# A change to a kernel

A Trainium2 kernel in Tile. Each change is traced through the code before it is run; then its result is given, and at the end why.

## The inputs

From the reference program:

~~~python
kernel_name = 'mk_decoder_postln_d2_seqx_r8_086ed8'
~~~

The reference program's inputs, by name, type and shape:

~~~text
x: float32 [32, 56, 128]
ctx_1024: float32 [32, 1500, 128]
L0_attn_wq: float32 [128, 128]
L0_attn_bq: float32 [128]
L0_attn_wk: float32 [128, 128]
L0_attn_bk: float32 [128]
L0_attn_wv: float32 [128, 128]
L0_attn_bv: float32 [128]
L0_attn_wo: float32 [128, 128]
L0_attn_bo: float32 [128]
L0_xattn_Wk: float32 [128, 128]
L0_xattn_Wv: float32 [128, 128]
L0_xattn_bv: float32 [128]
L0_xattn_Wq: float32 [128, 128]
L0_xattn_bq: float32 [128]
L0_xattn_Wo: float32 [128, 128]
L0_xattn_bo: float32 [128]
L0_ffn_w_up: float32 [8, 512, 128]
L0_ffn_w_down: float32 [8, 128, 512]
L0_ffn_b_up: float32 [8, 512]
L0_ffn_b_down: float32 [8, 128]
L0_ffn_w_router: float32 [8, 128]
L1_attn_ln_g: float32 [128]
L1_attn_ln_b: float32 [128]
L1_attn_mix_w: float32 [128, 1, 3]
L1_attn_mix_b: float32 [128]
L1_attn_Wi: float32 [128, 128]
L1_attn_bi: float32 [128]
L1_attn_Wsin: float32 [128, 32]
L1_attn_bsin: float32 [32]
L1_attn_Wd: float32 [128, 32]
L1_attn_bd: float32 [32]
L1_attn_Wsel: float32 [128, 32]
L1_attn_bsel: float32 [32]
L1_attn_Wso: float32 [32, 128]
L1_attn_bso: float32 [128]
L1_attn_Wg: float32 [128, 128]
L1_attn_bg: float32 [128]
L1_attn_Wout: float32 [128, 128]
L1_attn_bout: float32 [128]
L1_xattn_ln_gamma: float32 [128]
L1_xattn_ln_beta: float32 [128]
L1_xattn_w_q: float32 [128, 1024]
L1_xattn_w_kv: float32 [128, 2048]
L1_xattn_w_out: float32 [1024, 128]
L1_xattn_b_out: float32 [128]
L1_xattn_gate: float32 [1]
L1_ffn_shared_gate: float32 [256, 128]
L1_ffn_shared_up: float32 [256, 128]
L1_ffn_shared_down: float32 [128, 256]
L1_ffn_gate_w: float32 [8, 128, 256]
L1_ffn_up_w: float32 [8, 128, 256]
L1_ffn_down_w: float32 [8, 256, 128]
L1_ffn_router_w: float32 [8, 128]
L1_ffn_routing_bias: float32 [8]
~~~

## The kernel

This version passes the check below. Parts that the changes do not touch are left out, as marked.

~~~python
import math
from contextlib import ExitStack
import concourse.bass as bass
import concourse.tile as tile
from concourse import mybir
from concourse.masks import make_identity
from concourse._compat import with_exitstack
F32 = mybir.dt.float32
AF = mybir.ActivationFunctionType
ALU = mybir.AluOpType
AX = mybir.AxisListType
B, S, D, SK = 32, 56, 128, 1500
TP = 2 * S
NPAIR = B // 2
NJ = 2
G = 2 * NJ
T = NJ * TP
GROUPS = [[0], [1]] + [[p, p + 1] for p in range(2, NPAIR, 2)]
NG = len(GROUPS)
H0, DH0, WIN = 16, 8, 32
H1, DH1 = 16, 64
E = 8
U0, U1 = 512, 256
SD = 32
PK, CK = 125, 12
PSPLIT = 112
NS, CS = 3, 4
EPS = 1e-5
NEG = -1.0e30
SQ = [
    "wq0", "wk0", "wv0", "wo0", "xq0", "xk0", "xv0", "xo0", "wi1", "wg1", "wout1",
]
C_SIN = len(SQ) * D
C_DEC = C_SIN + SD
C_SEL = C_DEC + SD
C_R0 = C_SEL + SD
C_R1 = C_R0 + E
N_SQ = C_R1 + E
VEC = [
    "bq0", "bk0", "bv0", "xbq0", "xbv0", "lng1", "lnb1", "mixb1", "mw0", "mw1", "mw2",
    "bi1", "bg1", "bso1", "xg1", "xb1",
]
C_BUP = len(VEC)
N_VEC = C_BUP + E * U0 // D
SVEC = ["bsin1", "bdec1", "bsel1"]
ROW = ["bo0", "xbo0", "bout1", "xbo1"]
C_RB = len(ROW) * D
C_GATE = C_RB + E
N_ROW = C_GATE + 1
CYCLE = 1 / 2400
MATMUL_MIN, TRANSPOSE = 0.23, 0.145
PRE_US, POST_US, PAIR_US = 74.0, 31.0, 80.5
PROJECT_US = 3.6
BLOCKS = ((0, 512), (512, 384))
# ... lines 55 to 74 left out
):
    nc = tc.nc
    PSUM = bass.MemoryType.PSUM
    P = 128
    NQ = H1 * S
    const = ctx.enter_context(tc.tile_pool(name="const", bufs=1))
    p_s = ctx.enter_context(tc.tile_pool(name="p_s", bufs=3, space=PSUM))
    p_v = ctx.enter_context(tc.tile_pool(name="p_v", bufs=2, space=PSUM))
    p_t = ctx.enter_context(tc.tile_pool(name="p_t", bufs=1, space=PSUM))
    p_f = ctx.enter_context(tc.tile_pool(name="p_f", bufs=2, space=PSUM))
    dram = ctx.enter_context(tc.tile_pool(name="dram", bufs=1, space=bass.MemoryType.DRAM))
    place = {"aside": None}
    def bank(pool, tag):
        if pool is p_f and place["aside"]:
            pool, tag = p_s, "s"
        return pool.tile([P, 512], F32, tag=tag, name=tag)
    class Aside:
        def __init__(self, parts, thread):
            self.parts, self.thread = [[t, 0] for t in parts], thread
            self.slots, self.turn = {}, {}
        def tile(self, shape, tag, bufs):
            n = math.prod(shape[1:])
            if tag not in self.slots:
                self.slots[tag], self.turn[tag] = [], 0
                for _ in range(bufs):
                    part = next(p for p in self.parts if p[1] + n <= p[0].shape[1])
                    assert part is not self.parts[-1] or self.thread.over
                    self.slots[tag].append(part[0][:, part[1] : part[1] + n])
                    part[1] += n
            t = self.slots[tag][self.turn[tag]]
            self.turn[tag] = (self.turn[tag] + 1) % len(self.slots[tag])
            t = t[: shape[0]]
            if len(shape) == 3:
                t = t.rearrange("p (a b) -> p a b", a=shape[1])
            return t
    class Shelf:
        def __init__(self, name, bufs):
            self.pool, self.bufs = ctx.enter_context(tc.tile_pool(name=name, bufs=bufs)), bufs
        def tile(self, shape, dtype, tag, name, bufs=None):
            if place["aside"]:
                return place["aside"].tile(shape, tag, bufs or self.bufs)
            return self.pool.tile(shape, dtype, tag=tag, name=name, bufs=bufs or self.bufs)
    clock = {"pe": 0.0}
    def mm(ps, lhsT, rhs, start=True, stop=True):
        nc.tensor.matmul(ps, lhsT=lhsT, rhs=rhs, start=start, stop=stop)
        n = math.prod(rhs.shape[1:])
        k, m = lhsT.shape[0], math.prod(lhsT.shape[1:])
        part = 0.5 if k <= 32 else 0.25 if m <= 32 else 0.5 if m <= 64 else 1.0
        clock["pe"] += part * max(4 * n * CYCLE + 0.016, MATMUL_MIN)
    def tr(ps, in_):
        k = in_.shape[0]
        nc.tensor.transpose(ps, in_, ident[:k, :k])
        clock["pe"] += TRANSPOSE
    ident = const.tile([P, P], F32, name="ident")
    make_identity(nc, ident)
    sq = const.tile([P, N_SQ], F32, name="sq")
    nc.sync.dma_start(sq[:, : 4 * D], sq_w[:, : 4 * D])
    vec = const.tile([P, N_VEC], F32, name="vec")
    nc.sync.dma_start(vec, vecs)
    row = const.tile([P, N_ROW], F32, name="row")
    nc.sync.dma_start(row, rows.to_broadcast([P, N_ROW]))
    svec = const.tile([SD, len(SVEC)], F32, name="svec")
    nc.sync.dma_start(svec, svecs)
    wso = const.tile([SD, D], F32, name="wso")
    nc.sync.dma_start(wso, wso1)
    bdn = const.tile([E, D], F32, name="bdn")
    nc.sync.dma_start(bdn, bdn0)
    w_sh = const.tile([P, 3 * U1], F32, name="w_sh")
    m1 = const.tile([P, H1, D], F32, name="m1")
    n1 = const.tile([P, H1, D], F32, name="n1")
    cxN = [const.tile([PK, CK, D + 1], F32, name=f"cxN{i}") for i in range(2)]
    amN = [const.tile([PK, CK, D + 1], F32, name=f"amN{i}") for i in range(2)]
    amT = const.tile([P, CK * PK], F32, name="amT")
    for t in (*cxN, *amN):
        nc.gpsimd.memset(t[:, :, D : D + 1], 1.0)
    memT = [dram.tile([P, CK * PK], F32, tag=f"memT{b}", name=f"memT{b}") for b in range(B)]
    qo = [const.tile([P, 2, NQ], F32, name=f"qo{i}") for i in range(3)]
    qpad0 = const.tile([P, G, 64], F32, name="qpad")
    nc.gpsimd.memset(qpad0, 0.0)
    hp0 = const.tile([P, G, S + 2], F32, name="hp")
    nc.gpsimd.memset(hp0, 0.0)
    def load_context(t, b):
        rows_of = mem[b].rearrange("(p c) d -> p c d", p=PK)
        for lo, hi in ((0, PSPLIT), (PSPLIT, PK)):
            nc.sync.dma_start(t[lo:hi, :, :D], rows_of[lo:hi])
    def sqw(name):
        i = SQ.index(name)
        return sq[:, i * D : (i + 1) * D]
    def vcol(name):
        i = VEC.index(name)
        return vec[:, i : i + 1]
    def rowb(name):
        i = ROW.index(name)
        return row[:TP, i * D : (i + 1) * D]
    hmask = const.tile([P, H0], F32, name="hmask")
    nc.gpsimd.memset(hmask, 1.0)
    nc.gpsimd.affine_select(
        out=hmask, in_=hmask, compare_op=ALU.is_ge, fill=0.0, base=0,
        pattern=[[-DH0, H0]], channel_multiplier=1,
    )
    nc.gpsimd.affine_select(
        out=hmask, in_=hmask, compare_op=ALU.is_ge, fill=0.0, base=DH0 - 1,
        pattern=[[DH0, H0]], channel_multiplier=-1,
    )
    hmask4 = const.tile([P, 4], F32, name="hmask4")
    nc.vector.tensor_reduce(hmask4, hmask.rearrange("p (g r) -> p r g", g=4), AX.X, ALU.max)
    vmask = const.tile([P, 4, 32], F32, name="vmask")
    nc.gpsimd.memset(vmask, 1.0)
    for base, sign, op in ((0, 1, ALU.is_ge), (DH0 - 1, -1, ALU.is_ge)):
        nc.gpsimd.affine_select(
            out=vmask, in_=vmask, compare_op=op, fill=0.0, base=base,
            pattern=[[-sign * DH0, 4], [sign, 32]], channel_multiplier=0,
        )
    wmask = const.tile([TP, TP], F32, name="wmask")
    nc.gpsimd.memset(wmask, 0.0)
    for base, step, mult in ((WIN, -1, 1), (WIN, 1, -1)):
        nc.gpsimd.affine_select(
            out=wmask, in_=wmask, compare_op=ALU.is_ge, fill=NEG, base=base,
            pattern=[[step, TP]], channel_multiplier=mult,
        )
    nc.gpsimd.affine_select(
        out=wmask[:, :S], in_=wmask[:, :S], compare_op=ALU.is_ge, fill=NEG,
        base=S - 1, pattern=[[0, S]], channel_multiplier=-1,
    )
    nc.gpsimd.affine_select(
        out=wmask[:, S:], in_=wmask[:, S:], compare_op=ALU.is_ge, fill=NEG,
        base=-S, pattern=[[0, S]], channel_multiplier=1,
    )
    eid = const.tile([TP, NJ, E], F32, name="eid")
    nc.gpsimd.iota(
        eid, pattern=[[0, NJ], [1, E]], base=0, channel_multiplier=0,
        allow_small_or_imprecise_dtypes=True,
    )
    eid_far = const.tile([TP, NJ, E], F32, name="eid_far")
    nc.gpsimd.tensor_scalar(eid_far, eid, float(E), None, ALU.add)
    mhalf = const.tile([P, 1], F32, name="mhalf")
    nc.gpsimd.memset(mhalf, -0.5)
    tgate = const.tile([P, 1], F32, name="tgate")
    nc.scalar.activation(tgate, row[:, C_GATE : C_GATE + 1], AF.Tanh)
    gbias = const.tile([TP, D], F32, name="gbias")
    nc.gpsimd.tensor_scalar(gbias, rowb("xbo1"), tgate[:TP], None, ALU.mult)
    hbg = const.tile([P, 1], F32, name="hbg")
    nc.gpsimd.tensor_scalar(hbg, vcol("bg1"), 0.5, None, ALU.mult)
    hsv = const.tile([SD, len(SVEC)], F32, name="hsv")
    nc.gpsimd.tensor_scalar(hsv, svec, 0.5, None, ALU.mult)
    hwso = const.tile([SD, D], F32, name="hwso")
    nc.gpsimd.tensor_scalar(hwso, wso, 0.5, None, ALU.mult)
    def fold_heads(hw):
        for dst, a, b, sc in ((m1, 0, 1, DH1**-0.5), (n1, 2, 3, 1.0)):
            for q in range(2):
                for par in range(2):
                    ps = bank(p_v, "v")
                    r0 = par * DH1
                    for i in range(4):
                        mm(
                            ps[:, i * D : (i + 1) * D],
                            hw[r0 : r0 + DH1, a, 4 * q + i, :],
                            hw[r0 : r0 + DH1, b, 4 * q + i, :],
# ... lines 233 to 238 left out
    sbig = ctx.enter_context(tc.tile_pool(name="sbig", bufs=1))
    mid = Shelf("mid", 1)
    work = Shelf("work", 2)
    tiny = Shelf("tiny", 4)
    wst = ctx.enter_context(tc.tile_pool(name="wst", bufs=2))
    def here(tile, tag):
        return place["aside"].tile(tile.shape, tag, 1) if place["aside"] else tile
    def contexts_0():
        return amN if place["aside"] else cxN
    def wide_tile(tag, n=T, bufs=1):
        return work.tile([P, T], F32, tag=tag, name=tag, bufs=bufs)[:, :n]
    def tok_tile(tag, bufs=2):
        return work.tile([TP, D], F32, tag=tag, name=tag, bufs=bufs)
    def big_tile(i):
        return mid.tile([P, H0 * TP], F32, tag=f"big{i}", name=f"big{i}")
    def hidden_tile():
        return mid.tile([P, U0 // D, T], F32, tag="hT", name="hT", bufs=2)
    def pair(t, j):
        return t[:, j * TP : (j + 1) * TP]
    def linear(lhsT, rhs, n, m=P):
        ps = bank(p_f, "f")
        mm(ps[:m, :n], lhsT, rhs)
        return ps[:m, :n]
    def affine(out, in_, bias, scale=1.0):
        nc.scalar.activation(out, in_, AF.Identity, bias=bias, scale=scale)
    def transposed(tiles):
        ps = bank(p_f, "f")
        for j, t in enumerate(tiles):
            tr(pair(ps, j), t)
        return ps[:, : len(tiles) * TP]
    def to_features(tiles, tag):
        t = wide_tile(tag)[:, : len(tiles) * TP]
        nc.vector.tensor_copy(t, transposed(tiles))
        return t
    def moments(r):
        st = tiny.tile([TP, 6], F32, tag="st", name="st")
        nc.vector.bn_stats(st, r)
        mv = tiny.tile([TP, 2], F32, tag="mv", name="mv")
        nc.vector.bn_aggr(mv, st)
        return mv
    def scaled(r, mv, mul, add, tag, bufs=2):
        rs = tiny.tile([TP, 1], F32, tag="rs", name="rs")
        nc.gpsimd.tensor_scalar(rs, mv[:, 1:2], mul, add, ALU.mult, ALU.add)
        nc.gpsimd.tensor_tensor(rs, rs, mhalf[:TP], ALU.pow)
        y = tok_tile(tag, bufs)
        nc.vector.tensor_scalar(y, r, mv[:, 0:1], rs, ALU.subtract, ALU.mult)
        return y
    def normalize(r, tag, bufs=2):
        return scaled(r, moments(r), 1.0, EPS, tag, bufs)
    def normalize_twice(r, tag, bufs=2):
        mv = moments(r)
        h = scaled(r, mv, 1.0 + EPS, EPS * EPS, "h")
        return scaled(r, mv, 1.0, EPS, tag, bufs), h
    def plus(a, b, tag="r"):
        r = tok_tile(tag)
        nc.vector.tensor_tensor(r, a, b, ALU.add)
        return r
    def ahead(a, b, tag="res", bufs=2):
        r = tok_tile(tag, bufs)
        nc.gpsimd.tensor_tensor(r, a, b, ALU.add)
        return r
    obias = const.tile([TP, D], F32, name="obias")
    nc.vector.tensor_tensor(
        obias, linear(vcol("bv0").to_broadcast([P, TP]), sqw("wo0"), D, TP), rowb("bo0"), ALU.add
    )
    HOP, NORM, LOAD = 2.5, 6.0, 14.0
    def self_attention(xs):
        nj, nt = len(xs), len(xs) * TP
        xT = to_features(xs, "xT")
        res = [ahead(t, obias) for t in xs]
        yield HOP
        qT, kT, oT = wide_tile("qT0", nt), wide_tile("kT0", nt), wide_tile("oT0", nt)
        affine(qT, linear(sqw("wq0"), xT, nt), vcol("bq0"))
        yield 0
        affine(kT, linear(sqw("wk0"), xT, nt), vcol("bk0"))
        yield 0
        vs, kbs = [], []
        for j in range(nj):
            v = hidden_tile().rearrange("p u t -> p (u t)")[:TP, : H0 * 32]
            v = v.rearrange("p (h f) -> p h f", h=H0)
            nc.vector.tensor_tensor(
                v.rearrange("p (i r) f -> p i r f", i=4),
                linear(pair(xT, j), sqw("wv0"), D, TP)
                .rearrange("p (i f) -> p i f", i=4).unsqueeze(2).to_broadcast([TP, 4, 4, 32]),
                vmask[:TP].unsqueeze(1).to_broadcast([TP, 4, 4, 32]),
                ALU.mult,
            )
            kb = mid.tile([P, 4, TP], F32, tag="kb", name="kb", bufs=2)
            nc.gpsimd.tensor_tensor(
                kb,
                pair(kT, j).unsqueeze(1).to_broadcast([P, 4, TP]),
                hmask4.unsqueeze(2).to_broadcast([P, 4, TP]),
                ALU.mult,
            )
            vs.append(v)
            kbs.append(kb)
            yield HOP
        w = 4 * TP
        for j in range(nj):
            s = big_tile(0)[:TP]
            s3 = s.rearrange("p (h k) -> p h k", h=H0)
            mx = tiny.tile([TP, H0], F32, tag="mx16", name="mx16")
            for i0 in (0, 2):
                pss = []
                for i in (i0, i0 + 1):
                    r = slice(32 * i, 32 * i + 32)
                    ps = bank(p_f, "f")
                    mm(ps[:TP, :w], pair(qT, j)[r], kbs[j][r].rearrange("p h k -> p (h k)"))
                    pss.append(ps)
                for i, ps in zip((i0, i0 + 1), pss):
                    c = slice(4 * i, 4 * i + 4)
                    nc.vector.scalar_tensor_tensor(
                        s3[:, c, :],
                        ps[:TP, :w].rearrange("p (h k) -> p h k", h=4),
                        DH0**-0.5,
                        wmask.unsqueeze(1).to_broadcast([TP, 4, TP]),
                        ALU.mult, ALU.add,
                    )
                    nc.vector.tensor_reduce(mx[:, c], s3[:, c, :], AX.X, ALU.max)
                    nc.vector.tensor_tensor(
                        s3[:, c, :], s3[:, c, :],
                        mx[:, c].unsqueeze(2).to_broadcast([TP, 4, TP]), ALU.subtract,
                    )
                    nc.scalar.activation(
                        s[:, i * w : (i + 1) * w], s[:, i * w : (i + 1) * w], AF.Exp
                    )
                yield 0
            yield 2.5
            st = big_tile(1)[:TP]
            st3 = st.rearrange("p (h q) -> p h q", h=H0)
            for i in range(4):
                ps = bank(p_f, "f")
                for h in range(4):
                    tr(ps[:TP, h * TP : (h + 1) * TP], s3[:, 4 * i + h, :])
                nc.scalar.copy(st[:, i * w : (i + 1) * w], ps[:TP, :w])
                yield 0
            yield HOP
            pz = bank(p_f, "f")
            for r in range(4):
                for i in range(4):
                    mm(
                        pz[32 * i : 32 * i + 32, :TP], vmask[:TP, r, :], st3[:, 4 * i + r, :],
                        start=(r == 0), stop=(r == 3),
                    )
            po = bank(p_f, "f")
            for r in range(4):
                for i in range(4):
                    mm(
                        po[32 * i : 32 * i + 32, :TP], vs[j][:, 4 * i + r, :],
                        st3[:, 4 * i + r, :], start=(r == 0), stop=(r == 3),
                    )
            rz = work.tile([P, TP], F32, tag="o0", name="o0", bufs=1)
            nc.vector.reciprocal(rz, pz[:, :TP])
            nc.vector.tensor_tensor(pair(oT, j), po[:, :TP], rz, ALU.mult)
            yield HOP
        ys = []
        for j in range(nj):
            ys.append(normalize(plus(linear(pair(oT, j), sqw("wo0"), D, TP), res[j]), "y"))
            yield 0
        yield NORM
        return ys
    def load_x0(pp):
        cxN = contexts_0()
        for i in range(2):
            b = 2 * pp + i
            load_context(cxN[i], b)
    def cross_attention_0(xs, g):
        nj, nt, nb = len(xs), len(xs) * TP, 2 * len(xs)
        cxN, qpad = contexts_0(), here(qpad0, "qpad")[:, :nb]
        xT = to_features(xs, "xT")
        res = [ahead(t, rowb("xbo0")) for t in xs]
        yield HOP
        qp, oT, vT = wide_tile("qT0", nt), wide_tile("oT0", nt), wide_tile("kT0", nt)
        affine(qp, linear(sqw("xq0"), xT, nt), vcol("xbq0"))
        yield HOP
        nc.scalar.mul(
            qpad[:, :, :S],
            linear(sqw("xk0"), qp, nt).rearrange("p (b s) -> p b s", b=nb),
            1.0 / math.sqrt(D),
        )
        w = CS * PK
        for p in range(nj):
            cxT = [big_tile(i) for i in range(2)]
            for i in range(2):
                for k in range(NS):
                    ps = bank(p_f, "f")
                    for c in range(CS):
                        tr(ps[:, c * PK : (c + 1) * PK], cxN[i][:, k * CS + c, :D])
                    copy = nc.vector.tensor_copy if k == 1 else nc.scalar.copy
                    copy(cxT[i][:, k * w : (k + 1) * w], ps[:, :w])
                    yield 0
                nc.sync.dma_start(memT[2 * GROUPS[g][p] + i], cxT[i][:, : CK * PK])
            yield 0.4
            pr = cxT[0]
            mx = tiny.tile([P, NS], F32, tag="mx", name="mx")
            for k in range(NS):
                ps = bank(p_f, "f")
                for i in range(2):
                    mm(
                        ps[64 * i : 64 * i + 64, :w], qpad[:, 2 * p + i, :],
                        cxT[i][:, k * w : (k + 1) * w],
                    )
                nc.scalar.copy(pr[:, k * w : (k + 1) * w], ps[:, :w])
                nc.vector.tensor_reduce(
                    mx[:, k : k + 1], pr[:, k * w : (k + 1) * w], AX.X, ALU.max
                )
                yield 0
            nm = tiny.tile([P, 1], F32, tag="nm", name="nm")
            nc.vector.tensor_reduce(nm, mx, AX.X, ALU.max, negate=True)
            for k in range(NS):
                nc.scalar.activation(
                    pr[:, k * w : (k + 1) * w], pr[:, k * w : (k + 1) * w], AF.Exp, bias=nm
                )
            yield 5.0
            pt = cxT[1][:PK, : CK * P].rearrange("p (c q) -> p c q", c=CK)
            for k in range(NS):
                ps = bank(p_f, "f")
                for c in range(CS):
                    lo = (k * CS + c) * PK
                    tr(ps[:PK, c * P : (c + 1) * P], pr[:, lo : lo + PK])
                copy = nc.scalar.copy if k == 1 else nc.vector.tensor_copy
                copy(
                    pt[:, k * CS : (k + 1) * CS, :],
                    ps[:PK].rearrange("p (c q) -> p c q", c=CS),
                )
                yield 0
            yield 0.8
            po = bank(p_f, "f")
            for c in range(CK):
                for i in range(2):
                    mm(
                        po[64 * i : 64 * i + 64, : D + 1], pt[:, c, 64 * i : 64 * i + 64],
                        cxN[i][:, c, :], start=(c == 0), stop=(c == CK - 1),
                    )
            rz = tiny.tile([P, 1], F32, tag="rz", name="rz")
            nc.vector.reciprocal(rz, po[:, D : D + 1])
            o = work.tile([P, D], F32, tag="ao0", name="ao0")
            nc.scalar.activation(o, po[:, :D], AF.Copy, scale=rz)
            if p + 1 < nj:
                load_x0(GROUPS[g][p + 1])
            elif 1 < g < NG - 1:
                load_x0(GROUPS[g + 1][0])
            yield 2.5
            ps = bank(p_f, "f")
            tr(ps[:, :P], o)
            nc.vector.tensor_copy(
                pair(oT, p).rearrange("p (b s) -> p b s", b=2),
                ps[:, :P].rearrange("p (b s) -> p b s", b=2)[:, :, :S],
            )
            yield LOAD if p + 1 < nj else HOP
        affine(vT, linear(sqw("xv0"), oT, nt), vcol("xbv0"))
        yield HOP
        ys = []
        for j in range(nj):
            ys.append(normalize(plus(linear(pair(vT, j), sqw("xo0"), D, TP), res[j]), "y"))
            yield 0
        yield NORM
        return ys
    def top2(lg):
        nj = lg.shape[1]
        def col(tag):
            return tiny.tile([TP, nj], F32, tag=tag, name=tag, bufs=2)
        def all_(tag):
            return tiny.tile([TP, nj, E], F32, tag=tag, name=tag, bufs=2)
        def wide_of(c):
            return c.unsqueeze(2).to_broadcast([TP, nj, E])
        picks = []
        for n in range(2):
            m = col(f"m{n}")
            nc.vector.tensor_reduce(m, lg, AX.X, ALU.max)
            eq = all_("eq")
            nc.vector.tensor_tensor(eq, lg, wide_of(m), ALU.is_equal)
            nc.vector.scalar_tensor_tensor(eq, eq, -float(E), eid_far[:, :nj], ALU.mult, ALU.add)
            first = col("first")
            nc.vector.tensor_reduce(first, eq, AX.X, ALU.min)
            hot = all_(f"hot{n}")
            nc.vector.tensor_tensor(hot, eid[:, :nj], wide_of(first), ALU.is_equal)
            if n == 0:
                rest = all_("rest")
                nc.vector.scalar_tensor_tensor(rest, hot, NEG, lg, ALU.mult, ALU.add)
                lg = rest
            picks.append((m, hot))
        return picks
    def mix(picks, weights):
        nj = weights[0].shape[1]
        w = tiny.tile([TP, nj, E], F32, tag="wmix", name="wmix", bufs=2)
        t = tiny.tile([TP, nj, E], F32, tag="wtmp", name="wtmp", bufs=2)
        for dst, (_, hot), p in zip((w, t), picks, weights):
            nc.vector.tensor_tensor(dst, hot, p.unsqueeze(2).to_broadcast([TP, nj, E]), ALU.mult)
        nc.vector.tensor_tensor(w, w, t, ALU.add)
        return w
    def router(xT, c0, nj=NJ):
        ps = bank(p_f, "f")
        for j in range(nj):
            mm(ps[:TP, j * E : (j + 1) * E], pair(xT, j), sq[:, c0 : c0 + E])
        return ps[:TP, : nj * E].rearrange("p (j e) -> p j e", j=nj)
    def down(hT, w, nu, j):
        ps = bank(p_f, "f")
        for u in range(nu):
            mm(
                ps[:TP, :D], pair(hT[:, u, :], j), w[:, u * D : (u + 1) * D],
                start=(u == 0), stop=(u == nu - 1),
            )
        return ps[:TP, :D]
    def experts_0(xs):
        nj, nt = len(xs), len(xs) * TP
        nu = U0 // D
        def weights(e):
            wu = wst.tile([P, U0], F32, tag="w0", name="wu0", bufs=4)
            nc.sync.dma_start(wu, wup0[:, e * U0 : (e + 1) * U0])
            wd = wst.tile([P, U0], F32, tag="w0", name="wd0", bufs=4)
            nc.sync.dma_start(wd, wdn0[:, e * U0 : (e + 1) * U0])
            return wu, wd
        ws = weights(0)
        xT = to_features(xs, "xT")
        yield HOP
        lg = tiny.tile([TP, nj, E], F32, tag="lg", name="lg", bufs=2)
        nc.vector.tensor_copy(lg, router(xT, C_R0, nj))
        picks = top2(lg)
        p1 = tiny.tile([TP, nj], F32, tag="p1", name="p1", bufs=2)
        p2 = tiny.tile([TP, nj], F32, tag="p2", name="p2", bufs=2)
        nc.vector.tensor_tensor(p2, picks[1][0], picks[0][0], ALU.subtract)
        nc.scalar.activation(p2, p2, AF.Exp)
        nc.vector.tensor_scalar_add(p1, p2, 1.0)
        nc.vector.reciprocal(p1, p1)
        nc.vector.tensor_tensor(p2, p2, p1, ALU.mult)
        w = mix(picks, (p1, p2))
# ... lines 566 to 568 left out
        for e in range(E + 1):
            last = (ws, hT)
            if e < E:
                if e > 0:
                    ws = nxt
                if e + 1 < E:
                    nxt = weights(e + 1)
                hT = hidden_tile()[:, :, :nt]
                for u in range(nu):
                    nc.scalar.activation(
                        hT[:, u, :], linear(ws[0][:, u * D : (u + 1) * D], xT, nt), AF.Gelu,
                        bias=vec[:, C_BUP + e * nu + u : C_BUP + e * nu + u + 1],
                    )
                    yield 0
            if e == 0:
                wT = work.tile([E, T], F32, tag="wT", name="wT", bufs=1)[:, :nt]
                ps = bank(p_f, "f")
                for j in range(nj):
                    tr(pair(ps[:E], j), w[:, j, :])
                nc.vector.tensor_copy(wT, ps[:E, :nt])
                yield HOP
                for j in range(nj):
                    acc.append(plus(linear(pair(wT, j), bdn, D, TP), xs[j], "acc"))
            else:
                for j in range(nj):
                    nc.vector.scalar_tensor_tensor(
                        acc[j], down(last[1], last[0][1], nu, j),
                        w[:, j, e - 1 : e], acc[j], ALU.mult, ALU.add,
                    )
                    yield 0
        return acc
    def recurrent_mixer(both):
        nj, nt, nb = len(both), len(both) * TP, 2 * len(both)
        hp = hp0[:, :nb]
        res, hs = [], [h for _, h in both]
        for t, _ in both:
            r = tok_tile("res")
            nc.vector.scalar_tensor_tensor(r, t, 2.0, rowb("bout1"), ALU.mult, ALU.add)
            res.append(r)
        yield NORM
        affine(
            hp[:, :, 1 : S + 1], transposed(hs).rearrange("p (b s) -> p b s", b=nb),
            vcol("lnb1"), vcol("lng1"),
        )
        mT = wide_tile("xT", nt)
        m3 = mT.rearrange("p (b s) -> p b s", b=nb)
        nc.vector.tensor_scalar(
            m3, hp[:, :, 0:S], vcol("mw0"), vcol("mixb1"), ALU.mult, ALU.add
        )
        for k in (1, 2):
            nc.vector.scalar_tensor_tensor(
                m3, hp[:, :, k : k + S], vcol(f"mw{k}"), m3, ALU.mult, ALU.add
            )
        yield 2.8
        small = big_tile(0)[:SD]
        def state_in(c0, scale, bias, i):
            t = small[:, i * nt : (i + 1) * nt]
            nc.scalar.activation(
                t, linear(sq[:, c0 : c0 + SD], mT, nt, SD), AF.Tanh, bias=bias[:, i : i + 1],
                scale=scale,
            )
            return t
# ... lines 631 to 635 left out
        yield 0
        u, g = wide_tile("kT0", nt), wide_tile("qT0", nt)
        nc.scalar.activation(u, linear(sqw("wi1"), mT, nt), AF.Tanh, bias=vcol("bi1"))
        new = small[:, 3 * nt : 4 * nt]
        nc.vector.tensor_scalar(new, dec, -0.5, 0.5, ALU.mult, ALU.add)
        nc.vector.tensor_tensor(new, new, xst, ALU.mult)
        nc.vector.tensor_scalar(dec, dec, 0.5, 0.5, ALU.mult, ALU.add)
        nc.vector.memset(dec.rearrange("p (b s) -> p b s", b=nb)[:, :, 0:1], 0.0)
        sta = xst
        nc.vector.tensor_tensor_scan(sta, dec, new, 0.0, ALU.mult, ALU.add)
        nc.vector.scalar_tensor_tensor(sta, sel, 1.0, sta, ALU.add, ALU.mult)
        yield 0
        nc.scalar.activation(g, linear(sqw("wg1"), mT, nt), AF.Tanh, bias=hbg, scale=0.5)
        yield 2.5
        z = wide_tile("oT0", nt)
        nc.vector.scalar_tensor_tensor(
            z, linear(hwso, sta, nt), vcol("bso1"), u, ALU.add, ALU.subtract
        )
        nc.vector.scalar_tensor_tensor(z, g, 1.0, z, ALU.add, ALU.mult)
        nc.vector.scalar_tensor_tensor(z, z, 0.5, u, ALU.mult, ALU.add)
        yield 2.2
        ys = []
        for j in range(nj):
            ys.append(
                normalize_twice(plus(linear(pair(z, j), sqw("wout1"), D, TP), res[j]), "y")
            )
            yield 0
# ... lines 663 to 665 left out
    def query_input(both, g):
        nt = len(both) * TP
        for pp, (t, _) in zip(GROUPS[g], both):
            res1[pp] = ahead(t, gbias, "res1", 4)
        hs = [h for _, h in both]
        xT = wide_tile("xT", nt)
        affine(xT, transposed(hs), vcol("xb1"), vcol("xg1"))
        return xT
    def queries_1(xT, g):
        pairs = GROUPS[g]
        nt, nb = len(pairs) * TP, 2 * len(pairs)
        while not projected(pairs[-1] - 3):
            yield None
        for i in range(H1 // 2):
            ps = bank(p_f, "f")
            for k in range(2):
                mm(ps[:, k * nt : (k + 1) * nt], m1[:, 2 * i + k, :], xT)
            src = ps[:, : 2 * nt].rearrange("p (h b s) -> p b h s", h=2, b=nb)
            for j, pp in enumerate(pairs):
                dst = qo[pp % 3][:, :, 2 * i * S : (2 * i + 2) * S]
                copy = nc.scalar.copy if j else nc.vector.tensor_copy
                copy(
                    dst.rearrange("p b (h s) -> p b h s", h=2),
                    src[:, 2 * j : 2 * j + 2],
# ... lines 690 to 692 left out
    def projected(pp):
        return pp < 0 or pp in done
    def experts_1(xs):
        nu, nj = U1 // D, len(xs)
        n = nj * TP
        def weights(e):
            t = wst.tile([P, 3 * U1], F32, tag="w1", name="w1", bufs=3)
            for i, w in enumerate((gate1, up1, down1)):
                nc.sync.dma_start(t[:, i * U1 : (i + 1) * U1], w[:, e * U1 : (e + 1) * U1])
            return t
        xT = to_features(xs, "pxT")
        yield HOP
        lg = tiny.tile([TP, nj, E], F32, tag="lg", name="lg", bufs=2)
        nc.vector.tensor_tensor(
            lg, router(xT, C_R1, nj),
            row[:TP, C_RB : C_RB + E].unsqueeze(1).to_broadcast([TP, nj, E]), ALU.add,
        )
        nc.scalar.activation(lg, lg, AF.Exp, scale=-1.0)
        nc.vector.tensor_scalar_add(lg, lg, 1.0)
        nc.vector.reciprocal(lg, lg)
        picks = top2(lg)
        p1 = tiny.tile([TP, nj], F32, tag="p1", name="p1", bufs=2)
        p2 = tiny.tile([TP, nj], F32, tag="p2", name="p2", bufs=2)
        nc.vector.tensor_tensor(p2, picks[0][0], picks[1][0], ALU.add)
        nc.vector.reciprocal(p2, p2)
        nc.vector.tensor_scalar_mul(p2, p2, 0.5)
        nc.vector.tensor_tensor(p1, picks[0][0], p2, ALU.mult)
# ... lines 720 to 724 left out
        for e in range(E + 2):
            last = (ws, hT)
            if e <= E:
# ... lines 728 to 731 left out
                hT = mid.tile([P, nu, T], F32, tag="h1", name="h1", bufs=2)[:, :, :n]
                pg, pu = bank(p_f, "f"), bank(p_f, "f")
                for ps, lo in ((pg, 0), (pu, U1)):
                    for u in range(nu):
                        c = lo + u * D
                        mm(ps[:, u * n : (u + 1) * n], ws[:, c : c + D], xT)
                th = mid.tile([P, nu * T], F32, tag="th", name="th")[:, : nu * n]
                nc.scalar.activation(th, pg[:, : nu * n], AF.Tanh, scale=0.5)
# ... lines 740 to 764 left out
    def load_x(g):
        xs = []
        for pp in GROUPS[g]:
            t = tok_tile("xin", 4)
            nc.sync.dma_start(t, x[pp * TP : (pp + 1) * TP, :])
            xs.append(t)
        return xs
    xin = {}
    def behind_experts(acc, g):
        xs = yield from recurrent_mixer([normalize_twice(a, "y") for a in acc])
        xT = query_input(xs, g)
        yield HOP
        yield from queries_1(xT, g)
    def pre(g):
        if g == 1:
            yield from behind_experts(early.pop("acc"), 1)
            return
        xs = xin.pop(g)
        if g + 1 < NG:
            xin[g + 1] = load_x(g + 1)
        xs = yield from self_attention(xs)
        xs = yield from cross_attention_0(xs, g)
        acc = yield from experts_0(xs)
        yield NORM
        yield from behind_experts(acc, g)
    early = {}
    def opening(g):
        xs = load_x(g)
        load_x0(GROUPS[g][0])
        yield 0
        xs = yield from self_attention(xs)
        xs = yield from cross_attention_0(xs, g)
# ... lines 797 to 815 left out
    def post(k):
        xs, t0 = [], k * T
        for pp in (2 * k, 2 * k + 1):
# ... lines 819 to 827 left out
            yT = work.tile([P, TP], F32, tag="yT", name="yT")
# ... lines 829 to 845 left out
    def attention():
# ... lines 847 to 850 left out
        for i in range(len(blocks) + 2):
            cur = None
            if i < len(blocks):
# ... lines 854 to 857 left out
                s = sbig.tile([P, CK, n], F32, tag=f"s{n}", name=f"s{n}")[:PK]
                m = mid.tile([P, 2, 512], F32, tag="m", name="m")[:PK, :, :n]
# ... lines 860 to 914 left out
    def load_attended(b):
        load_context(amN[b % 2], b)
    def load_attended_T(b):
        nc.sync.dma_start(amT, memT[b])
    def maxima(blk, m):
        nt = blk[2] // P
        ps = bank(p_t, "t")
        for t in range(nt):
            tr(ps[:, t * PK : (t + 1) * PK], m[:, 0, t * P : (t + 1) * P])
        nm = tiny.tile([P, 4], F32, tag="nm1", name="nm1", bufs=2)
        nc.vector.tensor_reduce(
            nm[:, :nt], ps[:, : nt * PK].rearrange("p (t k) -> p t k", t=nt), AX.X, ALU.max,
            negate=True,
        )
        return nm
    def spread(blk, nm):
        n = blk[2]
        ps = bank(p_t, "t")
        for t in range(n // P):
            tr(ps[:PK, t * P : (t + 1) * P], nm[:, t : t + 1].to_broadcast([P, PK]))
        nb = mid.tile([PK, 512], F32, tag="nb", name="nb")[:, :n]
        nc.scalar.copy(nb, ps[:PK, :n])
        return nb
    def probabilities(blk, nb):
        _, _, n, s = blk
        def part(k):
            c = s[:, 3 * k : 3 * k + 3, :]
            nc.vector.tensor_tensor(
                c, c, nb.unsqueeze(1).to_broadcast([PK, 3, n]), ALU.add
            )
            nc.scalar.activation(c, c, AF.Exp)
        return [lambda k=k: part(k) for k in range(4)]
    def values(blk, t):
        b, _, _, s = blk
        po = bank(p_v, "v")
# ... lines 950 to 956 left out
        rz = tiny.tile([P, 1], F32, tag="rz1", name="rz1")
        nc.vector.reciprocal(rz, po[:, D : D + 1])
        o = work.tile([P, D], F32, tag="ao", name="ao", bufs=5)
        nc.scalar.activation(o, po[:, :D], AF.Copy, scale=rz)
        yield o
    def outputs(old):
        (b, q0, n, _), os = old
        ps = bank(p_t, "t")
        for t, o in enumerate(os):
            tr(ps[:, t * P : (t + 1) * P], o)
        nc.vector.tensor_copy(qo[(b // 2) % 3][:, b % 2, q0 : q0 + n], ps[:, :n])
        if q0 and b % 2:
            attended.add(b // 2)
    class Thread:
        def __init__(self, gen, aside=None):
            self.gen, self.spent, self.at, self.over = gen, 0.0, 0.0, False
            self.aside = aside
        def step(self):
            t0 = clock["pe"]
            place["aside"] = self.aside
            try:
                lat = next(self.gen)
            except StopIteration:
                lat, self.over = 0, True
            place["aside"] = None
            self.spent += clock["pe"] - t0
            self.at = clock["pe"] + (lat or 0)
            return lat is not None
        def drain(self, *others):
            while not self.over:
                if not self.step():
                    for o in others:
                        if not o.over:
                            o.step()
    flat = sbig.tile([P, CK, 512], F32, tag="s512", name="s512")
    flat = flat.rearrange("p c n -> p (c n)")
    room = sbig.tile([P, CK, 384], F32, tag="s384", name="s384")
    n_hw = 4 * H1 // 2 * D
    hw = flat[:, :n_hw].rearrange("p (a i d) -> p a i d", a=4, i=H1 // 2)
    spare = mid.tile([P, 2, 512], F32, tag="m", name="m")
# ... lines 997 to 1013 left out
        for t, at in ((leader, 0), (folding, 12), (follower, 6)):
# ... lines 1015 to 1023 left out
    def until(th, us):
        while not th.over and th.at <= clock["pe"] and th.spent < us:
            if not th.step():
                break
    def finish(th):
        while not th.over:
            if not th.step():
                for i, o in enumerate([o for o in posts if not o.over][:2]):
                    if i == 0 or o.spent < PROJECT_US:
                        o.step()
# ... lines 1034 to 1045 left out
        at = main.spent / PAIR_US
# ... lines 1047 to 1067 left out
    def units(w):
        e, u, d = w.shape
        return w.reshape(e, u // D, D, d).transpose(2, 0, 1, 3).reshape(D, -1)
    def heads(w):
        return w.reshape(H1 // 2, 2 * DH1, D).transpose(1, 0, 2)
# ... lines 1073 to 1087 left out
    row = [
        a["L0_attn_bo"], a["L0_xattn_bo"], a["L1_attn_bout"], a["L1_xattn_b_out"],
        a["L1_ffn_routing_bias"], a["L1_xattn_gate"],
    ]
# ... lines 1092 to 1127 left out
def kernel(**inputs):
# ... lines 1129 to 1132 left out
    for name, a in _packed(inputs).items():
        arrays[f"in_{name}_dram"] = a
        args.append(nc.dram_tensor(f"in_{name}_dram", a.shape, F32, kind="ExternalInput").ap())
    args.append(nc.dram_tensor("out_0_dram", (B * S, D), F32, kind="ExternalOutput").ap())
# ... lines 1137 to 1141 left out
~~~

## The check

Each version is built for the chip and then run in the instruction-level simulator with its race detector on. The run must end, and the outputs must be finite and agree with the reference within bounds. A version can fail by a data race, a semaphore race, a deadlock, NaN or inf, wrong values, a read of memory that it has not written, or a refusal by the build. The simulator fills memory that was never written with NaN and refuses most reads of bytes that still belong to an earlier tile. Tile gives a tile its slot at its first write; tiles of one tag take their slots in the order in which the code first writes them, while other ready work may be reordered; a deadlock over slots is found when the kernel is built.

## Change 1, to the kernel above

~~~diff
--- before.py
+++ after.py
@@ -178,28 +178,31 @@
     )
     hmask4 = const.tile([P, 4], F32, name="hmask4")
     nc.vector.tensor_reduce(hmask4, hmask.rearrange("p (g r) -> p r g", g=4), AX.X, ALU.max)
-    vmask = const.tile([P, 4, 32], F32, name="vmask")
+    vmask = const.tile([TP, 2, 32], F32, name="vmask")
     nc.gpsimd.memset(vmask, 1.0)
-    for base, sign, op in ((0, 1, ALU.is_ge), (DH0 - 1, -1, ALU.is_ge)):
+    lower = const.tile([TP, 2, 32], F32, name="lower")
+    nc.gpsimd.memset(lower, 1.0)
+    for t, first in ((vmask, 0), (lower, 1)):
+        for base, sign in ((-first * DH0, 1), ((first + 1) * DH0 - 1, -1)):
+            nc.gpsimd.affine_select(
+                out=t, in_=t, compare_op=ALU.is_ge, fill=0.0, base=base,
+                pattern=[[-sign * 2 * DH0, 2], [sign, 32]], channel_multiplier=0,
+            )
+    for t, base, mult in ((vmask, S - 1, -1), (lower, -S, 1)):
         nc.gpsimd.affine_select(
-            out=vmask, in_=vmask, compare_op=op, fill=0.0, base=base,
-            pattern=[[-sign * DH0, 4], [sign, 32]], channel_multiplier=0,
+            out=t, in_=t, compare_op=ALU.is_ge, fill=0.0, base=base,
+            pattern=[[0, 2], [0, 32]], channel_multiplier=mult,
         )
-    wmask = const.tile([TP, TP], F32, name="wmask")
+    nc.gpsimd.tensor_tensor(vmask, vmask, lower, ALU.add)
+    wmask = const.tile([P, S], F32, name="wmask")
     nc.gpsimd.memset(wmask, 0.0)
-    for base, step, mult in ((WIN, -1, 1), (WIN, 1, -1)):
-        nc.gpsimd.affine_select(
-            out=wmask, in_=wmask, compare_op=ALU.is_ge, fill=NEG, base=base,
-            pattern=[[step, TP]], channel_multiplier=mult,
-        )
-    nc.gpsimd.affine_select(
-        out=wmask[:, :S], in_=wmask[:, :S], compare_op=ALU.is_ge, fill=NEG,
-        base=S - 1, pattern=[[0, S]], channel_multiplier=-1,
-    )
-    nc.gpsimd.affine_select(
-        out=wmask[:, S:], in_=wmask[:, S:], compare_op=ALU.is_ge, fill=NEG,
-        base=-S, pattern=[[0, S]], channel_multiplier=1,
-    )
+    for b in range(2):
+        for base, step, mult in ((WIN, -1, 1), (WIN, 1, -1)):
+            nc.gpsimd.affine_select(
+                out=wmask[64 * b : 64 * b + 64], in_=wmask[64 * b : 64 * b + 64],
+                compare_op=ALU.is_ge, fill=NEG, base=base,
+                pattern=[[step, S]], channel_multiplier=mult,
+            )
     eid = const.tile([TP, NJ, E], F32, name="eid")
     nc.gpsimd.iota(
         eid, pattern=[[0, NJ], [1, E]], base=0, channel_multiplier=0,
@@ -303,92 +306,123 @@
     )
     HOP, NORM, LOAD = 2.5, 6.0, 14.0
     def self_attention(xs):
-        nj, nt = len(xs), len(xs) * TP
-        xT = to_features(xs, "xT")
+        nj, nt, nb = len(xs), len(xs) * TP, 2 * len(xs)
+        n_s, n_t = H0 * S, H0 // 2 * P
+        sa, sta = big_tile(0), big_tile(1)
+        xd = sta[:, n_t : n_t + 2 * nt].rearrange("p (b r s) -> p b r s", b=nb, r=2)
+        nc.vector.tensor_copy(
+            xd,
+            transposed(xs).rearrange("p (b s) -> p b s", b=nb)
+            .unsqueeze(2).to_broadcast([P, nb, 2, S]),
+        )
+        xT = xd[:, :, 0, :]
         res = [ahead(t, obias) for t in xs]
         yield HOP
-        qT, kT, oT = wide_tile("qT0", nt), wide_tile("kT0", nt), wide_tile("oT0", nt)
-        affine(qT, linear(sqw("wq0"), xT, nt), vcol("bq0"))
+        qpad = here(qpad0, "qpad")[:, :nb]
+        kT, oT = wide_tile("kT0", nt), wide_tile("oT0", nt)
+        affine(
+            qpad[:, :, :S],
+            linear(sqw("wq0"), xT, nt).rearrange("p (b s) -> p b s", b=nb), vcol("bq0"),
+        )
         yield 0
         affine(kT, linear(sqw("wk0"), xT, nt), vcol("bk0"))
         yield 0
         vs, kbs = [], []
         for j in range(nj):
-            v = hidden_tile().rearrange("p u t -> p (u t)")[:TP, : H0 * 32]
-            v = v.rearrange("p (h f) -> p h f", h=H0)
+            v = hidden_tile().rearrange("p u t -> p (u t)")[:TP, : 2 * H0 // 2 * 32]
+            v = v.rearrange("p (i r f) -> p i r f", i=8, r=2)
+            ps = bank(p_f, "f")
+            for b in range(2):
+                xb = xd[:, 2 * j + b].rearrange("p r s -> p (r s)")
+                mm(ps[:TP, b * D : (b + 1) * D], xb, sqw("wv0"))
             nc.vector.tensor_tensor(
-                v.rearrange("p (i r) f -> p i r f", i=4),
-                linear(pair(xT, j), sqw("wv0"), D, TP)
-                .rearrange("p (i f) -> p i f", i=4).unsqueeze(2).to_broadcast([TP, 4, 4, 32]),
-                vmask[:TP].unsqueeze(1).to_broadcast([TP, 4, 4, 32]),
+                v,
+                ps[:TP, : 2 * D].rearrange("p (i f) -> p i f", i=8)
+                .unsqueeze(2).to_broadcast([TP, 8, 2, 32]),
+                vmask.unsqueeze(1).to_broadcast([TP, 8, 2, 32]),
                 ALU.mult,
             )
             kb = mid.tile([P, 4, TP], F32, tag="kb", name="kb", bufs=2)
+            kb = kb.rearrange("p r t -> p (r t)").rearrange("p (b r k) -> p b r k", b=2, r=4)
             nc.gpsimd.tensor_tensor(
                 kb,
-                pair(kT, j).unsqueeze(1).to_broadcast([P, 4, TP]),
-                hmask4.unsqueeze(2).to_broadcast([P, 4, TP]),
+                pair(kT, j).rearrange("p (b k) -> p b k", b=2)
+                .unsqueeze(2).to_broadcast([P, 2, 4, S]),
+                hmask4.unsqueeze(1).unsqueeze(3).to_broadcast([P, 2, 4, S]),
                 ALU.mult,
             )
             vs.append(v)
             kbs.append(kb)
             yield HOP
-        w = 4 * TP
+        w = 4 * S
         for j in range(nj):
-            s = big_tile(0)[:TP]
+            s = sa[:, j * n_s : (j + 1) * n_s]
             s3 = s.rearrange("p (h k) -> p h k", h=H0)
-            mx = tiny.tile([TP, H0], F32, tag="mx16", name="mx16")
-            for i0 in (0, 2):
+            mx = tiny.tile([P, H0], F32, tag="mx16", name="mx16")
+            for q in range(2):
                 pss = []
-                for i in (i0, i0 + 1):
+                for i in (2 * q, 2 * q + 1):
                     r = slice(32 * i, 32 * i + 32)
                     ps = bank(p_f, "f")
-                    mm(ps[:TP, :w], pair(qT, j)[r], kbs[j][r].rearrange("p h k -> p (h k)"))
+                    for b in range(2):
+                        mm(
+                            ps[64 * b : 64 * b + 64, :w], qpad[r, 2 * j + b, :],
+                            kbs[j][r, b].rearrange("p r k -> p (r k)"),
+                        )
                     pss.append(ps)
-                for i, ps in zip((i0, i0 + 1), pss):
-                    c = slice(4 * i, 4 * i + 4)
+                for i, ps in zip((2 * q, 2 * q + 1), pss):
                     nc.vector.scalar_tensor_tensor(
-                        s3[:, c, :],
-                        ps[:TP, :w].rearrange("p (h k) -> p h k", h=4),
+                        s3[:, 4 * i : 4 * i + 4, :],
+                        ps[:, :w].rearrange("p (h k) -> p h k", h=4),
                         DH0**-0.5,
-                        wmask.unsqueeze(1).to_broadcast([TP, 4, TP]),
+                        wmask.unsqueeze(1).to_broadcast([P, 4, S]),
                         ALU.mult, ALU.add,
                     )
-                    nc.vector.tensor_reduce(mx[:, c], s3[:, c, :], AX.X, ALU.max)
-                    nc.vector.tensor_tensor(
-                        s3[:, c, :], s3[:, c, :],
-                        mx[:, c].unsqueeze(2).to_broadcast([TP, 4, TP]), ALU.subtract,
-                    )
-                    nc.scalar.activation(
-                        s[:, i * w : (i + 1) * w], s[:, i * w : (i + 1) * w], AF.Exp
-                    )
+                c = slice(8 * q, 8 * q + 8)
+                nc.vector.tensor_reduce(mx[:, c], s3[:, c, :], AX.X, ALU.max)
+                nc.vector.tensor_tensor(
+                    s3[:, c, :], s3[:, c, :],
+                    mx[:, c].unsqueeze(2).to_broadcast([P, 8, S]), ALU.subtract,
+                )
+                nc.scalar.activation(
+                    s[:, q * 2 * w : (q + 1) * 2 * w], s[:, q * 2 * w : (q + 1) * 2 * w], AF.Exp
+                )
                 yield 0
-            yield 2.5
-            st = big_tile(1)[:TP]
-            st3 = st.rearrange("p (h q) -> p h q", h=H0)
-            for i in range(4):
+        yield 2.5
+        for j in range(nj):
+            s = sa[:, j * n_s : (j + 1) * n_s]
+            st = sta[:TP, :n_t]
+            st3 = st.rearrange("p (h q) -> p h q", h=H0 // 2)
+            for i in range(2):
                 ps = bank(p_f, "f")
                 for h in range(4):
-                    tr(ps[:TP, h * TP : (h + 1) * TP], s3[:, 4 * i + h, :])
-                nc.scalar.copy(st[:, i * w : (i + 1) * w], ps[:TP, :w])
+                    c = (4 * i + h) * 2 * S
+                    tr(ps[:TP, h * P : (h + 1) * P], s[:, c : c + 2 * S])
+                nc.scalar.copy(st[:, i * 512 : (i + 1) * 512], ps[:TP])
                 yield 0
             yield HOP
             pz = bank(p_f, "f")
-            for r in range(4):
+            for r in range(2):
                 for i in range(4):
                     mm(
-                        pz[32 * i : 32 * i + 32, :TP], vmask[:TP, r, :], st3[:, 4 * i + r, :],
-                        start=(r == 0), stop=(r == 3),
+                        pz[32 * i : 32 * i + 32, :P], vmask[:, r, :], st3[:, 2 * i + r, :],
+                        start=(r == 0), stop=(r == 1),
                     )
             po = bank(p_f, "f")
-            for r in range(4):
-                for i in range(4):
-                    mm(
-                        po[32 * i : 32 * i + 32, :TP], vs[j][:, 4 * i + r, :],
-                        st3[:, 4 * i + r, :], start=(r == 0), stop=(r == 3),
-                    )
+            for b in range(2):
+                for r in range(2):
+                    for i in range(4):
+                        mm(
+                            po[32 * i : 32 * i + 32, b * S : (b + 1) * S],
+                            vs[j][:, 4 * b + i, r, :],
+                            st3[:, 2 * i + r, 64 * b : 64 * b + S],
+                            start=(r == 0), stop=(r == 1),
+                        )
             rz = work.tile([P, TP], F32, tag="o0", name="o0", bufs=1)
-            nc.vector.reciprocal(rz, pz[:, :TP])
+            nc.vector.reciprocal(
+                rz.rearrange("p (b s) -> p b s", b=2),
+                pz[:, :P].rearrange("p (b s) -> p b s", b=2)[:, :, :S],
+            )
             nc.vector.tensor_tensor(pair(oT, j), po[:, :TP], rz, ALU.mult)
             yield HOP
         ys = []
~~~

### Trace

1. The diff, hunk by hunk.
- Hunk 1a: `vmask` becomes [112, 2, 32]; new const tile `lower`; six `affine_select` and one add on GpSimd.
- Hunk 1b: `wmask` becomes [128, 56], built per 64-partition half.
- Hunk 2a: `sa`, `sta` (tags big0, big1, 1792 columns) taken once; `xd` sits in `sta[:, 1024:1024+2nt]`; queries go into `qpad`.
- Hunk 2b: `v` [112, 8, 2, 32] from two matmuls in one p_f bank; `kb` regrouped as (b, r, k).
- Hunk 2c: scores per batch at PSUM partitions 0 and 64; softmax for all j first.
- Hunk 2d: transposes of head pairs, `pz`, `po`, `rz` with new indices.

2. Masks. The old `vmask` form shows the rule: an element is kept where base + mult·p + pattern·index >= 0.
- `vmask`, first=0: f − 16r >= 0 and 7 + 16r − f >= 0, so f in [16r, 16r+7]. Then 55 − p >= 0 keeps rows 0..55.
- `lower`, first=1: −8 − 16r + f >= 0 and 15 + 16r − f >= 0, so f in [16r+8, 16r+15]; p − 56 >= 0 keeps rows 56..111.
- The sum gives rows 0..55 the even head 2r and rows 56..111 the odd head 2r+1 of each 32-feature group. Both tiles are memset before any read.
- `wmask[64b:64b+64]`: 32 + p − k >= 0 and 32 − p + k >= 0. Is p counted from the slice start or from partition 0? With a relative p, batch 1 gets |q−k| <= 32. With an absolute p = 64+q, the second condition becomes k >= 32+q, the wrong window, and wrong values would follow. No printed `affine_select` starts at a non-zero partition, and the Trainium skill does not say how this channel index counts. Its page "DVE: scalar operands, raw-bit mode, write accounting and state across instructions" counts engine channels from each instruction's start partition, but for VectorE only. The question stays open, leaning relative.
- Pad rows q = 56..63 keep k >= q−32 (31..55 for q=63), so no row is fully masked.

3. `xd`. For nj=2, nt=224: columns 1024..1472 of 1792; `st` uses 0..1024, so the two are disjoint. The copy writes every (b, r, s) before `xT = xd[:, :, 0, :]` is read. `xT` is a 3-D moving operand [128, 4, 56] with step 112 between batches, 224 columns, matching `ps[:m, :nt]`. `xb` is a contiguous 112-column stationary operand. `sa`: j=1 ends at 2·896 = 1792, exactly the tile width.

4. `qpad`. On the normal path `qpad0` is memset to 0 over all 64 columns and only `[:, :, :S]` is rewritten, so columns 56..63 are zero. Cross attention rewrites the same tile afterwards, and Tile orders it after the score matmuls. On the Aside path, `here` returns a slice of a borrowed tile; with bufs=1 the tag "qpad" returns the same slot in both functions. Who writes columns 56..63 there? No printed line does; `opening` and lines 997 to 1013 are left out. `cross_attention_0` reads `qpad[:, 2*p+i, :]` in all 64 columns from this slot and passed, so the bytes are written and finite at that point. The new first read comes earlier, in self attention. Allocation is also more relaxed: the tags xT and qT0 are carved later than before, and the total is unchanged. If the pad holds finite leftovers, pad queries stay in their own rows, the max subtraction bounds the exp, and `po` and `rz` select only `:S` columns. Unwritten bytes there would be a fault, but the deciding lines are not printed.

5. Values. `ps[:112, b*128:(b+1)*128]` holds V of batch b, rows (r', s) duplicated twice. Both matmuls use start=True on disjoint columns of one bank and nothing accumulates, so cleared bits cost no data. Viewed as i=8: index 4b+i is the feature group i of batch b. `v[(r', s), 4b+i, r, f]` keeps f of head 4i+2r+r'. Size `2*H0//2*32` = 512 = 8·2·32, within 896. The instruction has one PSUM input; the broadcast operand has three free dims.

6. Scores. `hmask4[p, r]` is 1 where (p//8) mod 4 = r. `kb` is 2·4·56 = 448 = 4·112 elements; its operands have three free dims, in SBUF, on GpSimd. For group i, `qpad[r, 2j+b, :]` is [32, 64], `kbs[j][r, b]` is [32, 224], output partitions 64b..64b+63. The two matmuls in one bank share the row tile 32i and differ in column tile. The Trainium skill page "PSUM — Partial Sum Buffer" forbids different row tiles in one bank at the same time and allows different column tiles; each i takes its own `bank(p_f, "f")`. Two banks are live against bufs=2, and both are read before the next q. All 128 partitions × 224 columns are written before the `scalar_tensor_tensor`. Its SBUF input `wmask` starts at partition 0. For q=1 the exp covers columns 448..896, equal to heads 8..15.

7. Transposes. Head pair m = 4i+h occupies `s[:, 112m : 112m+112]`; m=7 ends at 896. Input [128, 112] gives output [112, 128] with `ident[:128, :128]`; four fill 512 columns. `st3[(r', k), m, (b, q64)]` holds head 2m+r'. For j=1, `st` is overwritten in the same tile after the j=0 `pz`/`po` matmuls; Tile tracks that write-after-read.

8. `pz`. For group i, r: pair 2i+r is heads 4i+2r+r', and `vmask[:, r, :]` sends r'=0 to f in [16r, 16r+7], r'=1 to [16r+8, 16r+15]. Head 4i+2r+r' owns features 32i + 16r + 8r', which matches. Each i is its own quadrant with one start at r=0.

9. `po`. Do two groups collide in a quadrant? Order: b=0 r=0 (start), b=0 r=1 (stop), then b=1 r=0 (start). The b=0 group is complete before the b=1 start clears the bits, and matmuls complete in program order per the same PSUM page; data of columns 0..55 remains. b=1 r=1 adds on columns 56..111, whose bits b=1 r=0 set. The rhs `64b:64b+56` picks real queries. `rz` reads `pz` columns 0..55 and 64..119, each sum >= 1 because the row maximum yields exp(0). The layout (b s) agrees with `po[:, :112]`.

10. Slots. big0 and big1 have one slot. `sta` is now first written at the start of self attention and held until its last `po`. Earlier holders (cross attention, `small` in the mixer) belong to an earlier group's thread (`opening` or `pre`) and finish without needing anything later; the thread interleaving and part of `post` are left out. The tags hT and kb keep two live tiles against bufs=2. `pz` and `po` take the two p_f slots after the transpose banks were copied out. Constant space shrinks: `vmask` plus `lower` equals the old 512 bytes, `wmask` halves.

11. Weighing. Indices, bank use and accumulation order all close on printed lines. No fault is certain. The riskiest new access is the 64-column read `qpad[r, 2*j+b, :]`, closed by `nc.gpsimd.memset(qpad0, 0.0)` on the normal path and undecided on the Aside path; second is the partition origin of the `wmask` slices, which would give wrong values if absolute. The forecast is a pass.

Verdict before the run: it passes the check (chance of passing: 70 in 100).

### Result

The version passed the check.

## Why change 1 passed

A near version failed with a data race:

~~~text
PsumBankConflict: PSUM bank conflict (core 0): PE WRITE(f_248) and the earlier PE WRITE(f_248) both use PSUM bank 7, partitions 0-31, and nothing orders them: the earlier instruction is PE instruction #7 and engine PE is only synchronized with PE instructions through #4. PSUM collision: two Tensor Engine matmuls from different row tiles (stationary operands at SBUF partitions 0 and 32, tiling mode 32x64) write the same PSUM bank quadrant (partitions 0-63 and 0-63) without ordering. The PE array runs different row tiles of one tiling mode concurrently; on trn2 this is NRT error 1004 (PSUM_COLLISION) at 4 or more fp32 columns per matmul and silently wrong sums at 1-2 columns.
[cut]
~~~

From that version to this one:

~~~diff
--- before.py
+++ after.py
@@ -360,25 +360,24 @@
             s3 = s.rearrange("p (h k) -> p h k", h=H0)
             mx = tiny.tile([P, H0], F32, tag="mx16", name="mx16")
-            pss = []
             for q in range(2):
-                ps = bank(p_f, "f")
+                pss = []
                 for i in (2 * q, 2 * q + 1):
                     r = slice(32 * i, 32 * i + 32)
+                    ps = bank(p_f, "f")
                     for b in range(2):
                         mm(
-                            ps[64 * b : 64 * b + 64, (i % 2) * w : (i % 2 + 1) * w],
-                            qpad[r, 2 * j + b, :],
+                            ps[64 * b : 64 * b + 64, :w], qpad[r, 2 * j + b, :],
                             kbs[j][r, b].rearrange("p r k -> p (r k)"),
                         )
-                pss.append(ps)
-            for q, ps in enumerate(pss):
+                    pss.append(ps)
+                for i, ps in zip((2 * q, 2 * q + 1), pss):
+                    nc.vector.scalar_tensor_tensor(
+                        s3[:, 4 * i : 4 * i + 4, :],
+                        ps[:, :w].rearrange("p (h k) -> p h k", h=4),
+                        DH0**-0.5,
+                        wmask.unsqueeze(1).to_broadcast([P, 4, S]),
+                        ALU.mult, ALU.add,
+                    )
                 c = slice(8 * q, 8 * q + 8)
-                nc.vector.scalar_tensor_tensor(
-                    s3[:, c, :],
-                    ps[:, : 2 * w].rearrange("p (h k) -> p h k", h=8),
-                    DH0**-0.5,
-                    wmask.unsqueeze(1).to_broadcast([P, 8, S]),
-                    ALU.mult, ALU.add,
-                )
                 nc.vector.tensor_reduce(mx[:, c], s3[:, c, :], AX.X, ALU.max)
                 nc.vector.tensor_tensor(
@@ -389,5 +388,5 @@
                     s[:, q * 2 * w : (q + 1) * 2 * w], s[:, q * 2 * w : (q + 1) * 2 * w], AF.Exp
                 )
-            yield 0
+                yield 0
         yield 2.5
         for j in range(nj):
~~~

The weakest place is the score loop of `self_attention`. Each group `i` takes its stationary operand `qpad[r, 2 * j + b, :]` from partitions `32 * i` upward, so each `i` is a different row tile. The line `ps = bank(p_f, "f")` inside `for i in (2 * q, 2 * q + 1):` gives every row tile its own bank. The two matmuls left in one bank share `r` and write `ps[64 * b : 64 * b + 64, :w]`, which are disjoint partitions.

The deciding rule is in the Trainium skill, page "PSUM — Partial Sum Buffer": column tiles may share a bank, different row tiles of one tiling mode may not write the same bank and quadrant without synchronisation, and at 4 or more fp32 columns the chip raises error 1004. The message agrees.

The near version took one bank per `q` and separated the groups only by columns, `(i % 2) * w : (i % 2 + 1) * w`. Its message names stationary operands at partitions 0 and 32, tiling mode 32x64, both writing partitions 0-63 of bank 7. That is likely `i = 0` and `i = 1` with `b = 0`, each operand being [32, 64] and each output 224 columns wide. The kernel before the change also took its bank inside the `i` loop.

The trace in hindsight. Step 6 decided it: each `i` takes its own bank, the placement whose absence the near version's run punished. The pass settles two doubts for the simulator only: the sliced `wmask` `affine_select` of step 2 gave the right window, consistent with a channel index counted from the slice start, and the pad columns of the Aside `qpad` in step 4 were readable and harmless. On the chip both are not run. Step 2 rested on a guess; step 4 rested on the left-out end of `opening`, whose first lines are printed, and on left-out set-up lines, step 10 on the left-out thread interleaving.

To carry over. When small-K matmuls are packed with stationary operands sliced at different 32-partition offsets, check that the PSUM tile is taken inside the loop over that offset. Disjoint columns of one bank do not separate two row tiles.
